# A change to a kernel

A Trainium2 kernel in raw Bass. Each change is traced through the code before it is run; then its result is given, and at the end why.

## The inputs

From the reference program:

~~~python
kernel_name = 'mk_adaln_ffn_d1_seqx_r2_032373'
_drawn_inputs = setup_inputs
def setup_inputs(seed: int=0):
    np.random.seed(seed)
    _w = jnp.asarray
    def _rec_inputs():
        import jax
        import jax.numpy as jnp
        _rk = jax.random.key(seed)
        x = -0.000125 + 0.9999 * jax.random.normal(jax.random.fold_in(_rk, 1), (2, 2048, 512), jnp.float32)
        _lenS = 2048 - jax.random.randint(jax.random.fold_in(_rk, 7), (2,), 0, max(1, 2048 // 4) + 1, jnp.int32)
        _lenS2 = 2048 - jax.random.randint(jax.random.fold_in(_rk, 8), (2,), 0, max(1, 2048 // 4) + 1, jnp.int32)
        cond_1024 = jax.random.uniform(jax.random.fold_in(_rk, 11), (2, 512), jnp.float32, 0.0, 0.999927)
        return (x, cond_1024)
    x, cond_1024 = _rec_inputs()
    def _L0_cond_setup():
        import jax, jax.numpy as jnp
        import numpy as np
        DT = 0.001
        key = jax.random.key(seed)
        k1, k2 = jax.random.split(key)
        inputs = jax.random.normal(k1, (16, 1024, 512), dtype=jnp.float32)
        initial_state = jax.random.uniform(k2, (16, 512), dtype=jnp.float32)
        return {'inputs': inputs, 'initial_state': initial_state}
    _L0_cond_all = _L0_cond_setup()
    _L0_cond_in = {k: v for k, v in _L0_cond_all.items() if k in ()}
    del _L0_cond_all
    def _L0_ffn_setup():
        import jax, jax.numpy as jnp
        import numpy as np
        B, S, D = (4, 1024, 512)
        N_EXPERTS, EXPERT_SIZE = (16, 128)
        WIDTH = N_EXPERTS * EXPERT_SIZE
        key = jax.random.key(seed)
        k_x, k_w1, k_w2, k_g = jax.random.split(key, 4)
        x = jax.random.normal(k_x, (B, S, D), dtype=jnp.float32)
        w1 = jax.random.normal(k_w1, (D, WIDTH), dtype=jnp.float32) / np.sqrt(D).astype(np.float32)
        b1 = jnp.zeros((WIDTH,), dtype=jnp.float32)
        w2 = jax.random.normal(k_w2, (WIDTH, D), dtype=jnp.float32) / np.sqrt(WIDTH).astype(np.float32)
        b2 = jnp.zeros((D,), dtype=jnp.float32)
        return {'x': x, 'w1': w1, 'b1': b1, 'w2': w2, 'b2': b2}
    _L0_ffn_all = _L0_ffn_setup()
    _L0_ffn_in = {k: v for k, v in _L0_ffn_all.items() if k in ('w1', 'b1', 'w2', 'b2')}
    del _L0_ffn_all
    return {'x': x, 'cond_1024': cond_1024, 'L0_ffn_w1': _L0_ffn_in['w1'], 'L0_ffn_b1': _L0_ffn_in['b1'], 'L0_ffn_w2': _L0_ffn_in['w2'], 'L0_ffn_b2': _L0_ffn_in['b2']}
def setup_inputs(seed=0):
    import zlib
    import numpy as np
    out = dict(_drawn_inputs(seed))
    spreads = {'L0_ffn_b1': (0.0, 0.8), 'L0_ffn_b2': (0.0, 0.8)}
    factors = {}
    for name, (base, spread) in spreads.items():
        noise = np.random.default_rng([zlib.crc32(name.encode()), seed]).standard_normal(out[name].shape)
        drawn = base * np.exp(spread * noise) if base else spread * noise
        out[name] = jnp.asarray(drawn.astype(out[name].dtype))
    for name, factor in factors.items():
        out[name] = (out[name] * factor).astype(out[name].dtype)
    return out
~~~

## The kernel

This version passes the check below. Parts that the changes do not touch are left out, as marked.

~~~python
from contextlib import ExitStack
import numpy as np
import concourse.bass as bass
from concourse import mybir
ALU = mybir.AluOpType
ACT = mybir.ActivationFunctionType
AXIS = mybir.AxisListType
F32 = mybir.dt.float32
BF16 = mybir.dt.bfloat16
I32 = mybir.dt.int32
P = 128
DT = 0.001
PER_DT = float(np.float32(1.0 / float(np.float32(DT))))
def spike_ffn(nc, x, x_turned, cond, cond_cols, w1, w_pairs, b1_cols, b2, out):
    B, S, D = x.shape
    F = w1.shape[1]
    BLK = S // P
    DC = D // P
    FC = F // P
    NE = B * DC
# ... lines 21 to 25 left out
    WQ = 4
# ... lines 27 to 40 left out
    with ExitStack() as ctx:
        def sb(name, shape, dt=F32):
            return ctx.enter_context(nc.sbuf_tensor(name, shape, dt))
        def sem(name):
            return ctx.enter_context(nc.semaphore(name))
# ... lines 46 to 48 left out
        w_sb = sb("w_sb", [P, FC, 2, D])
        w1_sb = sb("w1_sb", [P, DC, F])
        total_two = [sb(f"total_two{b}", [P, TH, D]) for b in range(B)]
        total = [sb(f"total{b}", [P, D]) for b in range(B)]
        block_sum = sb("block_sum", [P, B, DC, P + 1])
        under = [sb(f"under{b}", [P, DC, P]) for b in range(B)]
# ... lines 55 to 58 left out
        block_hot = [sb(f"block_hot{b}", [P, DC, P], BF16) for b in range(B)]
        block_hot_t = [sb(f"block_hot_t{b}", [P, DC, P], BF16) for b in range(B)]
        token_under = sb("token_under", [P, NE, BLK + 1], BF16)
        token_hot = sb("token_hot", [P, NE, BLK], BF16)
# ... lines 63 to 70 stand in the diff
        ones_b = sb("ones_b", [P, P], BF16)
        upper_b = sb("upper_b", [P, P], BF16)
        up_to = sb("up_to", [P, P])
        ones = sb("ones", [P, P])
        token_keep = sb("token_keep", [P, DC * BLK], BF16)
        b1_col = sb("b1_col", [P, FC])
        relu_b1 = sb("relu_b1", [P, FC])
        minus_relu_b1 = sb("minus_relu_b1", [P, FC])
        start_c = sb("start_c", [P, NE])
        goal = sb("goal", [P, 2, NE])
        half_ulp = sb("half_ulp", [P, 2, NE])
        start_t = sb("start_t", [P, 2, NE])
        below = sb("below", [P, 2, NE])
        theta_p = sb("theta_p", [P, 2, NE])
        theta_q = sb("theta_q", [P, 2, NE])
        theta_c = sb("theta_c", [P, 2, NE])
        theta = sb("theta", [P, 2, NE])
        theta_sum = sb("theta_sum", [P, 2, NE])
        part_i = sb("part_i", [P, 1], I32)
        strip_i = sb("strip_i", [P, 1], I32)
        strip_first = sb("strip_first", [P, 1])
        name_i = sb("name_i", [P, P + 1], I32)
        name_f = sb("name_f", [P, P + 1])
        block_name = name_f[:, 0:P]
        slot_name = name_f[:, 1:P + 1]
        sixteen_i = sb("sixteen_i", [P, NE], I32)
        sixteen_f = sb("sixteen_f", [P, NE])
# ... lines 98 to 111 stand in the diff
        none_far = sb("none_far", [P, 1])
        from_general = sb("from_general", [P, 1], I32)
        general_x = sb("general_x", [P, D])
# ... lines 115 to 125 stand in the diff
        w2_sb = w_sb[:, :, 1, :]
        hidden = [w_sb[:, m // 4, 0, m % 4 * P:(m % 4 + 1) * P] for m in range(FC)]
        table_row = [w_sb[:, 4 + c, 0, :] for c in range(DC)]
# ... lines 129 to 138 left out
        own_near = again[:, 9, :].bitcast(I32)
# ... lines 140 to 143 left out
        own_at_i = sb("own_at_i", [P, 1], I32)
        own_token = sb("own_token", [P, 1])
        is_last = sb("is_last", [P, 1])
        ps_turn = psum("ps_turn")
        ps_met = psum("ps_met")
        ps_small = psum("ps_small")
        ps_idle = psum("ps_idle")
        ps_table = [psum(f"ps_table{c}") for c in range(DC)]
# ... lines 152 to 165 stand in the diff
        const_ready = sem("const_ready")
        ones_ready = sem("ones_ready")
        pool_step = sem("pool_step")
        dve_step = sem("dve_step")
# ... lines 170 to 175 left out
        table_summed = sem("table_summed")
        table_rows_ready = sem("table_rows_ready")
# ... lines 178 to 180 left out
        sums_ready = sem("sums_ready")
# ... lines 182 to 185 left out
        sixteen_got = [sem(f"sixteen_got{b}") for b in range(B)]
# ... lines 187 to 190 left out
        tokens_counted = sem("tokens_counted")
        general_run = sem("general_run")
# ... lines 193 to 199 stand in the diff
        general_got = sem("general_got")
        odd_ready = sem("odd_ready")
        checks_summed = sem("checks_summed")
        redo_ready = sem("redo_ready")
        strip_first_ready = sem("strip_first_ready")
        strips_summed = sem("strips_summed")
# ... lines 206 to 215 stand in the diff
        row_ready = sem("row_ready")
        singles_scattered = sem("singles_scattered")
# ... lines 218 to 232 left out
        def over(ap, n):
            return ap.rearrange("p (t o) -> p t o", o=1).to_broadcast([P, ap.shape[1], n])
        def along(ap, m):
            return ap.rearrange("p (o k) -> p o k", o=1).to_broadcast([P, m, ap.shape[1]])
        def own(b):
            return slice(b * DC, (b + 1) * DC)
# ... lines 239 to 242 left out
        def _(sp):
            def load_pair(m):
                sp.dma_start(w_sb[:, m, :, :], w_pairs[m * P:(m + 1) * P, :, :]).then_inc(w_in[m], 16)
            def load_x(h):
                b, half = h // XH, h % XH
                tokens = slice(half * TH, (half + 1) * TH)
                sp.dma_start(x_sb[b][:, tokens, :], x_blk[b, :, tokens, :]).then_inc(x_in[b][half], 16)
            sp.dma_start(w_sb[:, 0, 0, :], w_pairs[0:P, 0, :]).then_inc(w_in[0], 16)
            sp.dma_start(w_sb[:, 0, 1, :], w_pairs[0:P, 1, :]).then_inc(w2_first_in, 16)
            load_pair(1)
            sp.dma_start(start_c[:, :], cond_cols).then_inc(start_in, 16)
# ... lines 254 to 267 left out
            load_x(14)
            load_x(15)
# ... lines 270 to 278 stand in the diff
            for b, q in ((0, 0), (0, 1), (0, 2), (0, 3), (1, 3), (1, 0), (1, 2), (1, 1)):
                store_idle(b, q)
            for b in range(B):
                sp.wait_ge(idle_stored[b], 16 * XQ)
            sp.wait_ge(singles_scattered, 16 * NE)
            sp.wait_ge(general_scattered, 16)
        @block.gpsimd
        def _(pool):
            steps = [0]
            def chain(ins):
                steps[0] += 1
                ins.then_inc(pool_step, 1)
                pool.wait_ge(pool_step, steps[0])
            chain(pool.memset(ones[:, :], 1.0))
            pool.sem_inc(ones_ready, 1)
# ... lines 294 to 296 left out
            pool.iota(part_i[:, :], pattern=[[1, 1]], base=0, channel_multiplier=1).then_inc(const_ready, 1)
            pool.iota(name_i[:, :], pattern=[[1, P + 1]], base=0, channel_multiplier=0).then_inc(const_ready, 1)
            pool.iota(sixteen_i[:, :], pattern=[[P * P, NE]], base=0, channel_multiplier=P).then_inc(const_ready, 1)
            pool.affine_select(out=up_to[:, :], in_=ones[:, :], compare_op=ALU.is_ge, fill=0.0, base=0,
# ... lines 301 to 304 left out
            pool.affine_select(out=ident_b[:, :], in_=ident_b[:, :], compare_op=ALU.not_equal, fill=1.0, base=0,
                               pattern=[[-1, P]], channel_multiplier=1).then_inc(const_ready, 1)
# ... lines 307 to 319 stand in the diff
                                        compute_op=ALU.add).then_inc(singles_scattered, 16)
            def add_idle(b, begin, end):
                for t in range(begin, end):
# ... lines 323 to 330 stand in the diff
            for b in range(B):
                if b == 1:
                    pool.wait_ge(general_listed, 1)
                    pool.indirect_dma_start(out=general_x[:, :], out_offset=None, in_=x_rows,
                                            in_offset=bass.IndirectOffsetOnAxis(ap=from_general[:, :], axis=0)
                                            ).then_inc(general_got, 16)
                pool.wait_ge(idle_stored[b], 16 * XQ)
                for c in range(DC):
                    col = b * DC + c
                    pool.wait_ge(table_rows_ready, c + 1)
                    add_row(to_single[:, col:col + 1], table_row[c])
# ... lines 342 to 344 left out
            pool.indirect_dma_start(out=out_rows, out_offset=bass.IndirectOffsetOnAxis(ap=to_general[:, :], axis=0),
                                    in_=new_row, in_offset=None, bounds_check=last_row, oob_is_err=False
                                    ).then_inc(general_scattered, 16)
# ... lines 348 to 353 stand in the diff
                    with pool.Fori(1, redo) as tile:
                        pool.wait_ge(again_at_ready, tile + b * BLK)
                        pool.sem_inc(passed, 1)
                        pool.indirect_dma_start(out=own_x, out_offset=None, in_=x_rows,
                                                in_offset=bass.IndirectOffsetOnAxis(ap=own_at_i[:, :], axis=0)
                                                ).then_inc(again_got, 16)
                        pool.wait_ge(again_row_ready, tile + b * BLK)
                        pool.sem_inc(passed, 1)
                        pool.indirect_dma_start(out=out_rows,
                                                out_offset=bass.IndirectOffsetOnAxis(ap=own_at_i[:, :], axis=0),
                                                in_=own_row, in_offset=None, bounds_check=last_row,
                                                oob_is_err=False).then_inc(again_scattered, 16)
                        pool.wait_ge(again_scattered, tile * 16 + b * BLK * 16)
                        pool.sem_inc(passed, 1)
                    pool.sem_inc(passed, 1)
                pool.sem_inc(passed, 1)
        @block.scalar
        def _(act):
            steps = [0]
            def chain(ins):
                steps[0] += 1
                ins.then_inc(act_step, 1)
                act.wait_ge(act_step, steps[0])
# ... lines 377 to 382 left out
            def copy_blocks(b):
                act.wait_ge(blocks_turned, b + 1)
                act.activation(block_hot_t[b][:, :, :], ps_small[:, :].rearrange("p (c k) -> p c k", c=DC),
                               ACT.Copy).then_inc(blocks_copied, 1)
            def copy_sums(b):
                act.wait_ge(blocks_compared, b + 1)
                act.activation(block_sum[:, b, :, 1:P + 1], ps_turn[:, :].rearrange("p (c k) -> p c k", c=DC),
                               ACT.Copy).then_inc(sums_ready, 1)
# ... lines 391 to 399 left out
            for m in range(2, FC):
                table_chunk(m, slice(0, D))
# ... lines 402 to 408 left out
            act.activation(idle_base[:, :], ps_idle[:, :], ACT.Copy).then_inc(strips_copied, 1)
            act.wait_ge(idle_summed, 1)
            act.activation(idle_row[:, :], ps_idle[:, :], ACT.Copy).then_inc(idle_copied, 1)
            copy_blocks(1)
            def relu_hidden(m, summed, count, ready):
# ... lines 414 to 423 stand in the diff
                for b in range(B):
                    with act.Fori(1, redo) as tile:
                        act.wait_ge(again_spk_turned, tile + b * BLK)
                        act.activation(spk_t[:, :, :], ps_small[:, :].rearrange("p (c k) -> p c k", c=DC),
                                       ACT.Copy).then_inc(again_spk_copied, 1)
                        for m in range(FC):
                            relu_hidden(m, again_hidden_summed, tile * FC + (b * BLK * FC - FC + m + 1),
                                        again_hidden_ready)
                    act.sem_inc(passed, 1)
                act.sem_inc(passed, 1)
            act.sem_inc(passed, 1)
        @block.vector
        def _(dve):
            steps = [0]
            def chain(ins):
                steps[0] += 1
                ins.then_inc(dve_step, 1)
                dve.wait_ge(dve_step, steps[0])
# ... lines 442 to 444 left out
            for n in range(2):
                dve.memset(goal[:, n, :], n + 1.0)
# ... lines 447 to 455 stand in the diff
                dve.tensor_scalar(minus_relu_b1[:, :], b1_col[:, :], -1.0, 0.0, ALU.mult, ALU.min).then_inc(b1_ready, 1)
                dve.wait_ge(w_in[0], 16)
                weights = table_hidden[:, 0, 0:P]
                chain(dve.tensor_scalar(weights, weights, PER_DT, b1_col[:, 0:1], ALU.mult, ALU.add))
# ... lines 460 to 462 left out
            def idle_by_hand(m):
# ... lines 464 to 467 left out
                step = dve.scalar_tensor_tensor(out=idle_part[:, :], in0=w2_sb[:, m, :], scalar=relu_b1[:, m:m + 1],
                                                in1=idle_part[:, :], op0=ALU.mult, op1=ALU.add)
# ... lines 470 to 473 left out
            def rise_levels():
# ... lines 475 to 478 left out
                dve.tensor_scalar(theta_p[:, :, :], below[:, :, :], -(1.0 - 2.0 ** -24), None, ALU.mult)
                chain(dve.tensor_scalar(theta_q[:, :, :], below[:, :, :], -1.0, None, ALU.mult))
                chain(dve.scalar_tensor_tensor(out=theta[:, :, :], in0=theta_q[:, :, :], scalar=2.0 ** -24 * (1 + 2.0 ** -10),
                                               in1=theta_q[:, :, :], op0=ALU.mult, op1=ALU.add))
                for guess in (theta_q, theta_p):
                    chain(dve.tensor_tensor(theta_c[:, :, :], guess[:, :, :], start_t[:, :, :], ALU.add))
                    chain(dve.tensor_tensor(theta_c[:, :, :], theta_c[:, :, :], goal[:, :, :], ALU.is_ge))
                    chain(dve.copy_predicated(theta[:, :, :], theta_c[:, :, :].bitcast(I32), guess[:, :, :]))
                chain(dve.tensor_scalar(theta_sum[:, :, :], theta[:, :, :], PER_DT, None, ALU.mult))
                chain(dve.tensor_scalar(theta_c[:, 0, :], theta[:, 0, :], 0.0, NEVER, ALU.is_le, ALU.mult))
                chain(dve.tensor_tensor(theta_sum[:, 0, :], theta_sum[:, 0, :], theta_c[:, 0, :], ALU.add))
# ... lines 490 to 495 stand in the diff
            def block_totals(b, begin, end):
                for h in range(begin, end):
# ... lines 498 to 507 left out
            def find_blocks(b):
                mine = own(b)
                dve.wait_ge(totals_summed, b + 1)
                chain(dve.tensor_tensor(under[b][:, :, :], ps_turn[:, :].rearrange("p (c k) -> p c k", c=DC),
                                        over(theta_sum[:, 0, mine], P), ALU.is_lt))
                dve.sem_inc(blocks_compared, 1)
                chain(dve.tensor_reduce(blocks_under[:, mine], under[b][:, :, :], AXIS.X, ALU.add))
                dve.scalar_tensor_tensor(out=sixteen_at[:, mine], in0=blocks_under[:, mine], scalar=float(P - 1),
                                         in1=sixteen_f[:, mine], op0=ALU.min, op1=ALU.add).then_inc(sixteen_listed, 1)
            def find_sums(b):
                mine = own(b)
                dve.wait_ge(sums_ready, b + 1)
                chain(dve.scalar_tensor_tensor(out=under[b][:, :, :], in0=under[b][:, :, :], scalar=DT,
                                               in1=block_sum[:, b, :, 1:P + 1], op0=ALU.mult, op1=ALU.mult))
                chain(dve.tensor_reduce(sum_at[:, mine], under[b][:, :, :], AXIS.X, ALU.max))
# ... lines 523 to 528 stand in the diff
                dve.wait_ge(sixteen_got[b], 16 * DC)
                chain(dve.tensor_scalar(flat, flat, 0.0, DT, ALU.max, ALU.mult))
                chain(dve.tensor_tensor_scan(climb[:, mine, :].rearrange("p e t -> p (e t)"), token_keep[:, :], flat, 0.0,
                                             ALU.mult, ALU.add))
                chain(dve.tensor_tensor(climb[:, mine, :], climb[:, mine, :], over(sum_at[:, mine], BLK), ALU.add))
                chain(dve.tensor_tensor(token_under[:, mine, 1:BLK], climb[:, mine, 0:BLK - 1],
                                        over(theta[:, 0, mine], BLK - 1), ALU.is_lt))
                chain(dve.tensor_tensor(token_hot[:, mine, :], token_under[:, mine, 0:BLK], token_under[:, mine, 1:BLK + 1],
                                        ALU.subtract))
                dve.sem_inc(token_ready, 1)
            def find_general(b):
                dve.wait_ge(tokens_counted, b + 1)
                chain(dve.tensor_scalar(many[b][:, :], ps_counts[b], 1.5, None, ALU.is_gt))
                chain(dve.tensor_tensor_scan(many_run[b][:, :], ones[:, 0:BLK], many[b][:, :], 0.0, ALU.mult, ALU.add))
                chain(dve.tensor_copy(grid[b][:, BLK:2 * BLK], ps_counts[b]))
                dve.sem_inc(general_run, 1)
            def number_general(b):
                dve.wait_ge(general_before, b + 1)
                chain(dve.scalar_tensor_tensor(out=grid[b][:, 0:BLK], in0=many_run[b][:, :], scalar=ps_before[b],
                                               in1=many[b][:, :], op0=ALU.add, op1=ALU.mult))
                dve.sem_inc(general_numbered, 1)
            def find_slots(b):
# ... lines 551 to 607 stand in the diff
                tokens = x_sb[b][:, begin:end, :]
                last = dve.tensor_tensor(tokens, tokens, along(ps_idle[:, :], end - begin), ALU.add)
                if end % TQ == 0:
                    last.then_inc(idle_added[b][end // TQ - 1], 1)
# ... lines 612 to 637 left out
            pick_blocks(1)
            find_general(0)
# ... lines 640 to 663 stand in the diff
            chain(dve.tensor_tensor(general_x[:, :], general_x[:, :], b2_row[:, :], ALU.add))
            dve.wait_ge(out_summed, 1)
            dve.tensor_tensor(new_row, ps_out[:, :], general_x[:, :], ALU.add).then_inc(row_ready, 1)
# ... lines 667 to 670 left out
            def round_down(to, sums):
                loop_chain(dve.tensor_copy(own_near, sums))
                loop_chain(dve.tensor_tensor(to, own_near, sums, ALU.is_gt))
                loop_chain(dve.tensor_tensor(to, own_near, to, ALU.subtract))
            def again_spikes(b, tile):
                dve.sem_inc(again_at_ready, 1)
# ... lines 677 to 687 left out
                dve.sem_inc(again_spk_ready, 1)
# ... lines 689 to 694 left out
                dve.sem_inc(again_row_ready, 1)
# ... lines 696 to 702 left out
            with dve.If(redo > 1):
                dve.wait_ge(again_init_in, 16)
                for b in range(B):
# ... lines 706 to 719 left out
                    dve.sem_inc(passed, 1)
                dve.sem_inc(passed, 1)
            dve.sem_inc(passed, 1)
        @block.tensor
        def _(pe):
# ... lines 725 to 728 left out
            def table_part(m, begin, end):
                if m == 0 and end == 1:
                    pe.wait_ge(first_columns_ready, 1)
                else:
                    pe.wait_ge(table_hidden_ready, parts_ready(m, end))
                if m == 0:
                    pe.wait_ge(w2_first_in, 16)
                for c in range(begin, end):
                    last = pe.matmul(ps_table[c][:, :], table_hidden[:, m, c * P:(c + 1) * P], w2_sb[:, m, :],
                                     start=(m == 0), stop=(m == FC - 1))
                if end == DC:
                    last.then_inc(table_summed, 1)
# ... lines 741 to 760 left out
            def sum_totals(b):
                pe.wait_ge(totals_ready, b + 1)
                if b > 0:
                    pe.wait_ge(sums_ready, b)
                else:
                    pe.wait_ge(const_ready, 4)
                for c in range(DC):
                    last = pe.matmul(ps_turn[:, c * P:(c + 1) * P], total[b][:, c * P:(c + 1) * P], up_to[:, :],
                                     start=True, stop=True)
                last.then_inc(totals_summed, 1)
            def turn_blocks(b):
# ... lines 772 to 776 left out
                for c in range(DC):
                    last = pe.matmul(ps_small[:, c * P:(c + 1) * P], block_hot[b][:, c, :], ident_b[:, :], start=True, stop=True)
                last.then_inc(blocks_turned, 1)
            def count_tokens(b):
                pe.wait_ge(token_ready, b + 1)
                for c in range(DC):
                    last = pe.matmul(ps_counts[b], block_hot[b][:, c, :], token_hot[:, b * DC + c, :],
                                     start=(c == 0), stop=(c == DC - 1))
                last.then_inc(tokens_counted, 1)
            def count_before(b):
                pe.wait_ge(general_run, b + 1)
                pe.wait_ge(const_ready, 7)
                last = pe.matmul(ps_before[b], upper_b[:, :], many_run[b][:, BLK - 1:BLK], start=True, stop=(b == 0))
                if b > 0:
                    last = pe.matmul(ps_before[b], ones_b[:, :], many_run[0][:, BLK - 1:BLK], start=False, stop=True)
                last.then_inc(general_before, 1)
            def give_back(b):
                pe.wait_ge(general_numbered, b + 1)
                pe.wait_ge(blocks_copied, b + 1)
# ... lines 796 to 810 stand in the diff
                        pe.wait_ge(ready, base + m - 1)
                    for c in range(DC):
                        last = pe.matmul(ps_hidden[m % 2][:, 0:P], w1_sb[:, c, m * P:(m + 1) * P],
                                         spk_t[:, c, :], start=(c == 0), stop=(c == DC - 1))
                    yield last
            def second_layer(ready, base):
                for m in range(FC):
                    pe.wait_ge(ready, base + m + 1)
                    last = pe.matmul(ps_out[:, :], hidden[m], w2_sb[:, m, :], start=(m == 0), stop=(m == FC - 1))
                return last
            pe.wait_ge(ones_ready, 1)
            for _ in range(WARM):
                pe.matmul(ps_small[:, 0:P], ones[:, :], ones[:, :], start=True, stop=True)
# ... lines 824 to 833 left out
            table_part(10, 0, 3)
            sum_totals(1)
            table_part(10, 3, DC)
            table_part(11, 0, 3)
            turn_blocks(0)
            table_part(11, 3, DC)
            count_tokens(0)
            add_strips(0, FC - BY_HAND + 1)
            count_before(0)
            table_part(12, 0, 1)
# ... lines 844 to 871 stand in the diff
                    for c in range(DC):
                        last = pe.transpose(ps_met[:, c * P:(c + 1) * P], block_sum[:, b, c, 1:P + 1], ident[:, :])
                    last.then_inc(again_turned, 1)
                    with pe.Fori(1, redo) as tile:
                        pe.wait_ge(again_spk_ready, tile + b * BLK)
                        for c in range(DC):
                            last = pe.transpose(ps_small[:, c * P:(c + 1) * P], own_spk[:, c * P:(c + 1) * P], ident[:, :])
                        last.then_inc(again_spk_turned, 1)
                        pe.wait_ge(again_spk_copied, tile + b * BLK)
                        base = tile * FC + (b * BLK * FC - FC)
                        for last in first_layer(again_hidden_ready, base):
                            last.then_inc(again_hidden_summed, 1)
                        second_layer(again_hidden_ready, base).then_inc(again_out_summed, 1)
                    pe.sem_inc(passed, 1)
                pe.sem_inc(passed, 1)
            pe.sem_inc(passed, 1)
def kernel(**inputs):
# ... lines 889 to 891 left out
    x, cond, w1, b1, w2, b2 = (np.asarray(inputs[n]) for n in (
        "x", "cond_1024", "L0_ffn_w1", "L0_ffn_b1", "L0_ffn_w2", "L0_ffn_b2"))
    B, S, D = x.shape
# ... lines 895 to 913 left out
~~~

## The check

Each version is built for the chip and then run in the instruction-level simulator with its race detector on. The run must end, and the outputs must be finite and agree with the reference within bounds. A version can fail by a data race, a semaphore race, a deadlock, NaN or inf, wrong values, a read of memory that it has not written, or a refusal by the build. The simulator fills memory that was never written with NaN and refuses most reads of bytes that still belong to an earlier tile.

## Change 1, to the kernel above

~~~diff
--- before.py
+++ after.py
@@ -63,8 +63,13 @@
         many = [sb(f"many{b}", [P, BLK]) for b in range(B)]
         many_run = [sb(f"many_run{b}", [P, BLK], BF16) for b in range(B)]
         grid = [sb(f"grid{b}", [P, 2 * BLK], BF16) for b in range(B)]
-        member = [sb(f"member{b}", [P, DC, P], BF16) for b in range(B)]
-        facts = sb("facts", [P, NE, 3], BF16)
+        member_run = [sb(f"member_run{b}", [P, DC], BF16) for b in range(B)]
+        place_hot = [sb(f"place_hot{b}", [P, DC, P], BF16) for b in range(B)]
+        facts_high = sb("facts_high", [P, NE, 3], BF16)
+        facts_low = sb("facts_low", [P, NE, 3], BF16)
+        w1_at = [sb(f"w1_at{b}", [P, 1], I32) for b in range(B)]
+        place_fact = [sb(f"place_fact{b}", [P, 2]) for b in range(B)]
+        place_slot = [sb(f"place_slot{b}", [P, P]) for b in range(B)]
         spk_t = sb("spk_t", [P, DC, P])
         ident = sb("ident", [P, P])
         ident_b = sb("ident_b", [P, P], BF16)
@@ -98,14 +103,13 @@
         blocks_under = sb("blocks_under", [P, NE])
         sum_at = sb("sum_at", [P, NE])
         sixteen_at = sb("sixteen_at", [P, NE], I32)
-        batch_row = sb("batch_row", [P, NE])
         rates = sb("rates", [P, NE, BLK])
         climb = sb("climb", [P, NE, BLK])
-        tokens_under = sb("tokens_under", [P, NE])
         slot_part = sb("slot_part", [P, DC, BLK])
         count_part = sb("count_part", [P, NE, BLK])
         met = sb("met", [P, NE])
-        slot = sb("slot", [P, NE])
+        is_member = sb("is_member", [P, NE])
+        place = sb("place", [P, NE])
         row_at = sb("row_at", [P, NE])
         not_single = sb("not_single", [P, NE])
         to_single = sb("to_single", [P, NE], I32)
@@ -115,11 +119,10 @@
         to_general = sb("to_general", [P, 1], I32)
         over_two = sb("over_two", [P, NE])
         under_zero = sb("under_zero", [P, NE])
-        checks = sb("checks", [P, 2])
+        checks = sb("checks", [P, 4])
         slot_count = sb("slot_count", [P, 1])
-        slot_place = sb("slot_place", [P, 2])
         slot_row = sb("slot_row", [P, 1])
-        crowd = sb("crowd", [P, 1])
+        crowd = sb("crowd", [P, 4])
         redo_f = sb("redo_f", [P, 1])
         redo_i = sb("redo_i", [P, 1], I32)
         table_hidden = w_sb[:, :, 0, :]
@@ -152,14 +155,18 @@
         ps_counts = [ps_met[:, b * BLK:(b + 1) * BLK] for b in range(B)]
         ps_before = [ps_met[:, 2 * BLK + b:2 * BLK + b + 1] for b in range(B)]
         ps_back = ps_met[:, 4 * BLK:4 * BLK + NE * 2 * BLK].rearrange("p (e k) -> p e k", e=NE)
-        ps_rows = ps_met[:, 4 * BLK + NE * 2 * BLK:4 * BLK + NE * 2 * BLK + 3]
+        ps_rows = ps_met[:, 4 * BLK + NE * 2 * BLK:4 * BLK + NE * 2 * BLK + 2]
+        ps_members = [ps_turn[:, b:b + 1] for b in range(B)]
+        ps_places = [ps_turn[:, (b + 1) * BLK:(b + 1) * BLK + 3] for b in range(B)]
+        w1_got_rows = [w1_sb[:, b, :] for b in range(B)]
         ps_hidden = [ps_turn, ps_small]
         ps_out = ps_table[0]
         ps_checks = ps_table[DC - 1]
         x_in = [[sem(f"x_in{b}_{h}") for h in range(XH)] for b in range(B)]
         w_in = [sem(f"w_in{m}") for m in range(FC)]
         w2_first_in = sem("w2_first_in")
-        w1_in = [sem(f"w1_in{i}") for i in range(WQ)]
+        w1_in = sem("w1_in")
+        w1_got = [sem(f"w1_got{b}") for b in range(B)]
         start_in = sem("start_in")
         b1_in = sem("b1_in")
         b2_in = sem("b2_in")
@@ -193,7 +200,12 @@
         general_before = sem("general_before")
         general_numbered = sem("general_numbered")
         given_back = sem("given_back")
-        members_ready = sem("members_ready")
+        members_counted = sem("members_counted")
+        members_before = sem("members_before")
+        places_ready = sem("places_ready")
+        places_summed = sem("places_summed")
+        places_listed = sem("places_listed")
+        slots_placed = sem("slots_placed")
         rows_summed = sem("rows_summed")
         singles_listed = sem("singles_listed")
         general_listed = sem("general_listed")
@@ -206,10 +218,8 @@
         strips_copied = sem("strips_copied")
         idle_summed = sem("idle_summed")
         idle_copied = sem("idle_copied")
-        adding = sem("adding")
         idle_added = [[sem(f"idle_added{b}_{q}") for q in range(XQ)] for b in range(B)]
         idle_stored = [sem(f"idle_stored{b}") for b in range(B)]
-        spk_ready = sem("spk_ready")
         hidden_summed = sem("hidden_summed")
         hidden_ready = sem("hidden_ready")
         out_summed = sem("out_summed")
@@ -270,9 +280,6 @@
             for m in range(11, FC):
                 load_pair(m)
             sp.dma_start(b2_row[:, :], b2.rearrange("(o d) -> o d", o=1).to_broadcast([P, D])).then_inc(b2_in, 16)
-            for i in range(WQ):
-                part = slice(i * (F // WQ), (i + 1) * (F // WQ))
-                sp.dma_start(w1_sb[:, :, part], w1.rearrange("(c p) f -> p c f", p=P)[:, :, part]).then_inc(w1_in[i], 16)
             def store_idle(b, q):
                 sp.wait_ge(idle_added[b][q], 1)
                 sp.dma_start(out_blk[b, :, piece(q), :], x_sb[b][:, piece(q), :]).then_inc(idle_stored[b], 16)
@@ -307,13 +314,18 @@
             pool.affine_select(out=upper_b[:, :], in_=ones_b[:, :], compare_op=ALU.is_gt, fill=0.0, base=0,
                                pattern=[[1, P]], channel_multiplier=-1).then_inc(const_ready, 1)
             last_row = pool.to_reg(ROWS - 1)
-            for b in range(B):
+            def get_sixteens(b):
                 pool.wait_ge(sixteen_listed, b + 1)
                 for c in range(DC):
                     col = b * DC + c
                     pool.indirect_dma_start(out=rates[:, col, :], out_offset=None, in_=x_sixteen,
                                             in_offset=bass.IndirectOffsetOnAxis(ap=sixteen_at[:, col:col + 1], axis=0)
                                             ).then_inc(sixteen_got[b], 16)
+            def get_w1(b):
+                pool.wait_ge(places_listed, b + 1)
+                pool.indirect_dma_start(out=w1_got_rows[b], out_offset=None, in_=w1,
+                                        in_offset=bass.IndirectOffsetOnAxis(ap=w1_at[b][:, :], axis=0)
+                                        ).then_inc(w1_got[b], 16)
             def add_row(to, row):
                 pool.indirect_dma_start(out=out_rows, out_offset=bass.IndirectOffsetOnAxis(ap=to, axis=0),
                                         in_=row, in_offset=None, bounds_check=last_row, oob_is_err=False,
@@ -323,8 +335,11 @@
                     last = pool.tensor_tensor(x_sb[b][:, t, :], x_sb[b][:, t, :], idle_row[:, :], ALU.add)
                     if t % TQ == TQ - 1:
                         last.then_inc(idle_added[b][t // TQ], 1)
+            get_sixteens(0)
+            get_sixteens(1)
+            get_w1(0)
             pool.wait_ge(idle_copied, 1)
-            pool.wait_ge(adding, 1)
+            get_w1(1)
             add_idle(1, 12, 16)
             add_idle(1, 8, 12)
             pool.wait_ge(singles_listed, 1)
@@ -348,6 +363,7 @@
             with pool.If(redo > 1):
                 pool.wait_ge(singles_scattered, 16 * NE)
                 pool.wait_ge(general_scattered, 16)
+                pool.dma_start(w1_sb[:, :, :], w1.rearrange("(c p) f -> p c f", p=P)).then_inc(w1_in, 16)
                 pool.dma_start(own_init, cond.rearrange("(o b) d -> o b d", o=1).to_broadcast([P, B, D])).then_inc(
                     again_init_in, 16)
                 for b in range(B):
@@ -414,10 +430,12 @@
                 act.wait_ge(summed, count)
                 act.activation(hidden[m], ps_hidden[m % 2][:, 0:P], ACT.Relu,
                                bias=b1_col[:, m:m + 1], scale=PER_DT).then_inc(ready, 1)
+            act.wait_ge(table_summed, FC)
+            act.activation(table_row[0], ps_table[0][:, :], ACT.Copy).then_inc(table_rows_ready, 1)
             for m in range(FC):
                 relu_hidden(m, hidden_summed, m + 1, hidden_ready)
-                if 1 <= m <= DC:
-                    act.activation(table_row[m - 1], ps_table[m - 1][:, :], ACT.Copy).then_inc(table_rows_ready, 1)
+                if 1 <= m < DC:
+                    act.activation(table_row[m], ps_table[m][:, :], ACT.Copy).then_inc(table_rows_ready, 1)
             act.wait_ge(redo_ready, 1)
             redo = redo_count(act)
             with act.If(redo > 1):
@@ -447,9 +465,11 @@
                 dve.memset(half_ulp[:, n, :], (n + 1.0) * 2.0 ** -25)
             dve.memset(token_under[:, :, 0:1], 1.0)
             dve.memset(token_under[:, :, BLK:BLK + 1], 0.0)
-            dve.memset(facts[:, :, 0:1], 1.0)
+            dve.memset(facts_low[:, :, 1:2], 0.0)
+            for c in range(DC):
+                dve.memset(facts_high[:, :, 0:1].rearrange("p (b c) o -> p b c o", b=B)[:, :, c:c + 1, :], float(c * P))
             for b in range(B):
-                dve.memset(batch_row[:, own(b)], float(b * S))
+                dve.memset(place_fact[b][:, 0:1], 1.0)
             chain(dve.memset(block_sum[:, :, :, 0:1], 0.0))
             def first_columns():
                 dve.wait_ge(b1_in, 16)
@@ -490,6 +510,7 @@
             def names():
                 dve.wait_ge(const_ready, 3)
                 chain(dve.tensor_copy(name_f[:, :], name_i[:, :]))
+                chain(dve.tensor_copy(facts_low[:, :, 0:1].rearrange("p e o -> p (e o)"), part_i[:, :].to_broadcast([P, NE])))
                 chain(dve.tensor_copy(sixteen_f[:, :], sixteen_i[:, :]))
                 chain(dve.tensor_scalar(strip_i[:, :], part_i[:, :], STRIP - 1, None, ALU.bitwise_and))
                 dve.tensor_scalar(strip_first[:, :], strip_i[:, :], 0.0, None, ALU.is_equal).then_inc(strip_first_ready, 1)
@@ -523,6 +544,8 @@
             def pick_blocks(b):
                 dve.tensor_tensor(block_hot[b][:, :, :], over(blocks_under[:, own(b)], P), along(block_name, DC),
                                   ALU.is_equal).then_inc(blocks_picked, 1)
+                chain(dve.tensor_scalar(facts_high[:, own(b), 2:3].rearrange("p e o -> p (e o)"), blocks_under[:, own(b)],
+                                        float(BLK), float(b * S), ALU.mult, ALU.add))
             def find_tokens(b):
                 mine = own(b)
                 flat = rates[:, mine, :].rearrange("p e t -> p (e t)")
@@ -551,57 +574,62 @@
                 mine = own(b)
                 dve.wait_ge(given_back, b + 1)
                 chain(dve.tensor_tensor(slot_part[:, :, :], ps_back[:, mine, 0:BLK], token_hot[:, mine, :], ALU.mult))
-                chain(dve.tensor_reduce(slot[:, mine], slot_part[:, :, :], AXIS.X, ALU.add))
-            def first_spikes():
-                chain(dve.tensor_tensor(spk_t[:, :, :], over(slot[:, own(0)], P), along(slot_name, DC), ALU.is_equal))
-            def second_spikes():
-                for c in range(DC):
-                    last = dve.scalar_tensor_tensor(out=spk_t[:, c, :], in0=slot_name, scalar=slot[:, DC + c:DC + c + 1],
-                                                    in1=spk_t[:, c, :], op0=ALU.is_equal, op1=ALU.add)
-                    if c < DC - 1:
-                        last.then_inc(dve_step, 1)
-                steps[0] += DC - 1
-                last.then_inc(spk_ready, 1)
+                with nc.allow_low_precision(reason="whole numbers that the type holds"):
+                    chain(dve.tensor_reduce(facts_high[:, mine, 1:2].rearrange("p e o -> p (e o)"), slot_part[:, :, :],
+                                            AXIS.X, ALU.add))
+            def count_members(b):
+                mine = own(b)
+                chain(dve.tensor_scalar(is_member[:, mine], facts_high[:, mine, 1:2].rearrange("p e o -> p (e o)"), 0.5, None,
+                                        ALU.is_gt))
+                chain(dve.tensor_tensor_scan(member_run[b][:, :], ones[:, 0:DC], is_member[:, mine], 0.0, ALU.mult, ALU.add))
+                dve.sem_inc(members_counted, 1)
+                with nc.allow_low_precision(reason="whole numbers that the type holds"):
+                    chain(dve.tensor_reduce(facts_low[:, mine, 2:3].rearrange("p e o -> p (e o)"),
+                                            token_under[:, mine, 1:BLK], AXIS.X, ALU.add))
+            def place_members(b):
+                mine = own(b)
+                dve.wait_ge(members_before, b + 1)
+                chain(dve.scalar_tensor_tensor(out=place[:, mine], in0=member_run[b][:, :], scalar=ps_members[b],
+                                               in1=is_member[:, mine], op0=ALU.add, op1=ALU.mult))
+                chain(dve.tensor_tensor(place_hot[b][:, :, :], over(place[:, mine], P), along(slot_name, DC), ALU.is_equal))
+                dve.sem_inc(places_ready, 1)
+            def list_places(b):
+                dve.wait_ge(places_summed, b + 1)
+                dve.tensor_copy(w1_at[b][:, :], ps_places[b][:, 0:1]).then_inc(places_listed, 1)
+                dve.tensor_copy(place_fact[b][:, 1:2], ps_places[b][:, 2:3])
+                dve.tensor_scalar(place_slot[b][:, :], slot_name, ps_places[b][:, 1:2], None, ALU.is_equal).then_inc(
+                    slots_placed, 1)
             def list_singles():
                 chain(dve.tensor_tensor(count_part[:, :, :], ps_back[:, :, BLK:2 * BLK], token_hot[:, :, :], ALU.mult))
                 chain(dve.tensor_reduce(met[:, :], count_part[:, :, :], AXIS.X, ALU.add))
-                chain(dve.tensor_reduce(tokens_under[:, :], token_under[:, :, 1:BLK], AXIS.X, ALU.add))
-                chain(dve.scalar_tensor_tensor(out=row_at[:, :], in0=blocks_under[:, :], scalar=float(BLK),
-                                               in1=tokens_under[:, :], op0=ALU.mult, op1=ALU.add))
+                chain(dve.tensor_tensor(row_at[:, :], facts_high[:, :, 2:3].rearrange("p e o -> p (e o)"),
+                                        facts_low[:, :, 2:3].rearrange("p e o -> p (e o)"), ALU.add))
                 chain(dve.tensor_scalar(not_single[:, :], met[:, :], 1.0, FAR, ALU.not_equal, ALU.mult))
-                chain(dve.tensor_tensor(row_at[:, :], row_at[:, :], batch_row[:, :], ALU.add))
                 dve.tensor_tensor(to_single[:, :], row_at[:, :], not_single[:, :], ALU.add).then_inc(singles_listed, 1)
-            def find_members():
-                for b in range(B):
-                    chain(dve.tensor_tensor(member[b][:, :, :], over(slot[:, own(b)], P), along(slot_name, DC), ALU.is_equal))
-                    chain(dve.tensor_scalar(facts[:, own(b), 1:2].rearrange("p e o -> p (e o)"), blocks_under[:, own(b)],
-                                            float(b * P), None, ALU.add))
-                chain(dve.tensor_copy(facts[:, :, 2:3].rearrange("p e o -> p (e o)"), tokens_under[:, :]))
-                dve.sem_inc(members_ready, 1)
             def find_odd():
                 dve.tensor_tensor(over_two[:, :].rearrange("p (b c) -> p b c", b=B), block_sum[:, :, :, P],
                                   theta_sum[:, 1, :].rearrange("p (b c) -> p b c", b=B), ALU.is_ge)
-                chain(dve.tensor_scalar(under_zero[:, :], start_c[:, :], 0.0, None, ALU.is_lt))
-                chain(dve.tensor_tensor(over_two[:, :], over_two[:, :], under_zero[:, :], ALU.add))
-                chain(dve.tensor_reduce(checks[:, 1:2], over_two[:, :], AXIS.X, ALU.add))
+                chain(dve.tensor_scalar(under_zero[:, :], start_c[:, :], 0.0, float(2 * P), ALU.is_lt, ALU.mult))
+                chain(dve.scalar_tensor_tensor(out=over_two[:, :], in0=over_two[:, :], scalar=float(2 * P), in1=under_zero[:, :],
+                                               op0=ALU.mult, op1=ALU.add))
+                chain(dve.tensor_reduce(checks[:, 3:4], over_two[:, :], AXIS.X, ALU.add))
             def count_crowd():
                 chain(dve.tensor_tensor(checks[:, 0:1], many_run[0][:, BLK - 1:BLK], many_run[1][:, BLK - 1:BLK], ALU.add))
+                for b in range(B):
+                    chain(dve.tensor_copy(checks[:, b + 1:b + 2], member_run[b][:, DC - 1:DC]))
                 dve.sem_inc(odd_ready, 1)
             def list_general():
                 dve.wait_ge(rows_summed, 1)
                 chain(dve.tensor_scalar(slot_count[:, :], ps_rows[:, 0:1], 1.0, None, ALU.max))
                 chain(dve.reciprocal(slot_count[:, :], slot_count[:, :]))
-                chain(dve.tensor_scalar(slot_place[:, :], ps_rows[:, 1:3], slot_count[:, 0:1], None, ALU.mult))
+                chain(dve.tensor_scalar(slot_row[:, :], ps_rows[:, 1:2], slot_count[:, 0:1], None, ALU.mult))
                 chain(dve.tensor_scalar(none_far[:, :], ps_rows[:, 0:1], 0.5, FAR, ALU.is_lt, ALU.mult))
-                chain(dve.scalar_tensor_tensor(out=slot_row[:, :], in0=slot_place[:, 0:1], scalar=float(BLK),
-                                               in1=slot_place[:, 1:2], op0=ALU.mult, op1=ALU.add))
                 dve.tensor_copy(from_general[:, :], slot_row[:, :])
                 dve.tensor_tensor(to_general[:, :], slot_row[:, :], none_far[:, :], ALU.add).then_inc(general_listed, 1)
             def judge():
                 dve.wait_ge(checks_summed, 1)
-                chain(dve.tensor_scalar(crowd[:, :], ps_checks[:, 0:1], P + 0.5, None, ALU.is_gt))
-                chain(dve.tensor_tensor(redo_f[:, :], ps_checks[:, 1:2], crowd[:, :], ALU.add))
-                chain(dve.tensor_scalar(redo_f[:, :], redo_f[:, :], 0.5, float(BLK), ALU.is_gt, ALU.mult))
+                chain(dve.tensor_scalar(crowd[:, :], ps_checks[:, 0:4], P + 0.5, float(BLK), ALU.is_gt, ALU.mult))
+                chain(dve.tensor_reduce(redo_f[:, :], crowd[:, :], AXIS.X, ALU.max))
                 dve.tensor_scalar(redo_i[:, :], redo_f[:, :], 1.0, None, ALU.add).then_inc(redo_ready, 1)
             def add_idle(b, begin, end):
                 dve.wait_ge(idle_copied, 1)
@@ -640,24 +668,26 @@
             find_sums(1)
             number_general(0)
             find_slots(0)
-            first_spikes()
+            count_members(0)
+            place_members(0)
             find_tokens(1)
+            list_places(0)
             find_general(1)
             number_general(1)
             find_slots(1)
-            second_spikes()
-            dve.sem_inc(adding, 1)
+            count_members(1)
+            place_members(1)
+            list_places(1)
             add_idle(0, 0, 4)
             add_idle(0, 4, 8)
             add_idle(0, 8, 12)
+            list_singles()
             add_idle(0, 12, 16)
-            list_singles()
-            find_members()
-            add_idle(1, 0, 4)
             find_odd()
             count_crowd()
+            add_idle(1, 0, 4)
+            add_idle(1, 4, 8)
             list_general()
-            add_idle(1, 4, 8)
             judge()
             dve.wait_ge(general_got, 16)
             dve.wait_ge(b2_in, 16)
@@ -796,15 +826,41 @@
                 for c in range(DC):
                     last = pe.matmul(ps_back[:, b * DC + c, :], block_hot_t[b][:, c, :], grid[b][:, :], start=True, stop=True)
                 last.then_inc(given_back, 1)
+            def count_members(b):
+                pe.wait_ge(members_counted, b + 1)
+                pe.wait_ge(sums_ready, B)
+                pe.matmul(ps_members[b], upper_b[:, :], member_run[b][:, DC - 1:DC], start=True, stop=True).then_inc(
+                    members_before, 1)
+            def sum_places(b):
+                pe.wait_ge(places_ready, b + 1)
+                for facts in (facts_high, facts_low):
+                    for c in range(DC):
+                        last = pe.matmul(ps_places[b], place_hot[b][:, c, :], facts[:, b * DC + c, :],
+                                         start=(facts is facts_high and c == 0), stop=(facts is facts_low and c == DC - 1))
+                last.then_inc(places_summed, 1)
             def sum_rows():
-                pe.wait_ge(members_ready, 1)
-                for e in range(NE):
-                    last = pe.matmul(ps_rows, member[e // DC][:, e % DC, :], facts[:, e, :], start=(e == 0), stop=(e == NE - 1))
+                pe.wait_ge(singles_listed, 1)
+                for b in range(B):
+                    last = pe.matmul(ps_rows, place_slot[b][:, :], place_fact[b][:, :], start=(b == 0), stop=(b == B - 1))
                 last.then_inc(rows_summed, 1)
+            def general_first(m):
+                if m >= 2:
+                    pe.wait_ge(hidden_ready, m - 1)
+                for b in range(B):
+                    last = pe.matmul(ps_hidden[m % 2][:, 0:P], w1_got_rows[b][:, m * P:(m + 1) * P], place_slot[b][:, :],
+                                     start=(b == 0), stop=(b == B - 1))
+                last.then_inc(hidden_summed, 1)
+            def general_second(m):
+                if m == 0:
+                    pe.wait_ge(table_rows_ready, 1)
+                pe.wait_ge(hidden_ready, m + 1)
+                last = pe.matmul(ps_out[:, :], hidden[m], w2_sb[:, m, :], start=(m == 0), stop=(m == FC - 1))
+                if m == FC - 1:
+                    last.then_inc(out_summed, 1)
             def sum_checks():
                 pe.wait_ge(odd_ready, 1)
                 pe.wait_ge(table_rows_ready, DC)
-                pe.matmul(ps_checks[:, 0:2], ones[:, :], checks[:, :], start=True, stop=True).then_inc(checks_summed, 1)
+                pe.matmul(ps_checks[:, 0:4], ones[:, :], checks[:, :], start=True, stop=True).then_inc(checks_summed, 1)
             def first_layer(ready, base):
                 for m in range(FC):
                     if m >= 2:
@@ -844,28 +900,39 @@
             join_strips()
             give_back(0)
             turn_blocks(1)
-            table_part(12, 1, DC)
+            table_part(12, 1, 2)
+            count_members(0)
+            table_part(12, 2, 3)
+            sum_places(0)
+            table_part(12, 3, DC)
             count_tokens(1)
             table_part(13, 0, 1)
             count_before(1)
             table_part(13, 1, 2)
             give_back(1)
-            table_part(13, 2, DC)
+            table_part(13, 2, 3)
+            count_members(1)
+            table_part(13, 3, DC)
+            sum_places(1)
             table_chunk(14)
             table_chunk(15)
-            pe.wait_ge(spk_ready, 1)
-            for i in range(WQ):
-                pe.wait_ge(w1_in[i], 16)
-            for m, last in enumerate(first_layer(hidden_ready, 0)):
-                last.then_inc(hidden_summed, 1)
-                if m == 11:
+            pe.wait_ge(slots_placed, B)
+            for b in range(B):
+                pe.wait_ge(w1_got[b], 16)
+            general_first(0)
+            general_first(1)
+            for m in range(FC):
+                general_second(m)
+                if m + 2 < FC:
+                    general_first(m + 2)
+                if m == 5:
                     sum_rows()
-            sum_checks()
-            second_layer(hidden_ready, 0).then_inc(out_summed, 1)
+                    sum_checks()
             pe.wait_ge(redo_ready, 1)
             redo = redo_count(pe)
             with pe.If(redo > 1):
                 pe.wait_ge(row_ready, 1)
+                pe.wait_ge(w1_in, 16)
                 for b in range(B):
                     for c in range(DC):
                         pe.transpose(ps_turn[:, c * P:(c + 1) * P], block_sum[:, b, c, 0:P], ident[:, :])
~~~

### Trace

1. The diff, in order.
   - Buffers: `member` and `facts` become `member_run`, `place_hot`, `facts_high`, `facts_low`, `w1_at`, `place_fact` and `place_slot`. `batch_row`, `tokens_under`, `slot` and `slot_place` go. `is_member` and `place` come. `checks` and `crowd` widen to 4.
   - PSUM: `ps_rows` narrows to 2. `ps_members` takes `ps_turn` columns 0 and 1, `ps_places` columns 16:19 and 32:35.
   - Semaphores: one `w1_in`, new `w1_got`, the member/place group and `slots_placed`. `adding`, `spk_ready` and `members_ready` go.
   - SP: the w1 load goes. Pool: `get_sixteens`, `get_w1`, and a w1 load inside the redo.
   - ACT: `table_row[0]` is copied first, after `table_summed` 16.
   - DVE: facts, member counting, placing, listing, new checks, new order.
   - PE: `count_members`, `sum_places`, `general_first`/`general_second`, with `sum_rows` and `sum_checks` at m == 5.

2. Are all bytes of the facts written before `sum_places`? `facts_high` column 0 is memset to c*128 for each c. Column 2 comes from `pick_blocks`, column 1 from `find_slots`. `facts_low` column 1 is memset 0, column 0 is copied from `part_i` in `names`, column 2 is reduced in `count_members`. All precede the `places_ready` increment, and the last writers are chained.

3. Does bf16 hold them? 0, 128, 256 and 384 are exact, and so is p up to 127. The row base is 16*k for batch 0, at most 2048. For batch 1 it is 2048+16*k; from 2048 to 4096 bf16 steps by 16, so it is exact. Slots up to 256 are exact. Token counts reach 15. The reductions to bf16 stand under `nc.allow_low_precision`; the scan to bf16 has the same form as `many_run`.

4. Place arithmetic. `is_member` is slot > 0.5. With flags 1,0,1,0, the run is 1,1,2,2. `upper_b` keeps i-k>0, so `ps_members` is the exclusive prefix over partitions. With prefix 5 the places are 6,0,7,0. Against `slot_name` 1..128 each member gets one place and a non-member none. An empty place sums to w1 row 0, slot 0, row 0. Slot 0 matches no name, so its `place_slot` row is zero, multiplied by finite w1 data. The gather fills all 128 rows of `w1_sb[:, b, :]` with 2048 values, index at most 511, so no unwritten byte is read.

5. Capacity: could more than 128 members in a batch arise? Mean rate is about 0.4*0.001, so about 0.82 of 512 channels cross, roughly 420 over 2048 tokens. About 18% share a token: some 76 members per batch. If 128 were passed, `checks` columns 1 and 2 exceed P+0.5 and the redo runs. Column 3 is scaled by 256, so one odd channel also trips 128.5.

6. `ps_turn` conflicts. PE `count_members(0)` waits `sums_ready` 2. That follows ACT's copy for b=1, which follows `blocks_compared` 2 from DVE, so both readers are done. DVE reads `ps_members[0]` in a chained instruction before `places_ready`, and PE writes `ps_places[0]` only after it. `count_members(1)` on PE needs `members_counted` 2, which DVE raises after `list_places(0)` and chained work; DVE is strict FIFO by the Trainium skill's PSUM page. `general_first(0)` waits `slots_placed` 2, after the last read of `ps_places[1]`. No overlap.

7. Accumulation bits: by the same Trainium skill page, PSUM, a starting matmul clears bits of the whole bank on the 32-partition quadrants its output touches. `sum_places` starts only at high, c=0, and its eight matmuls run without another `ps_turn` matmul between them. `general_first` runs two matmuls, b=0 and b=1, together. `ps_out`, `ps_rows` and `ps_checks` are in banks `ps_table[0]`, `ps_met` and `ps_table[3]`, so the long `ps_out` group is not cleared.

8. Deadlock walk. DVE `place_members(0)` needs PE `count_members(0)`. PE before that needs `turn_blocks(1)`, served by `pick_blocks(1)`, earlier on DVE. `sums_ready` 2 was already awaited in `find_sums(1)`. PE `sum_places(0)` needs `places_ready` 1, then `count_tokens(1)` needs `find_tokens(1)`. That needs `sixteen_got[1]`, issued by Pool before `get_w1(0)`. DVE `list_places(0)` needs only `sum_places(0)`. Round b=1 follows in the same order: PE `give_back(1)`, DVE count, PE count, DVE place, PE `sum_places(1)`, DVE list. No cycle.

9. Hidden pipeline. ACT waits `table_summed` 16; each `table_part` ending at DC raises one. `table_chunk` is left out, and 16 chunks are what FC implies. ACT copies `table_row[0]` into `w_sb[:,4,0,:]`, whose PE readers are over by then. `hidden[m]` lies in rows 0..3. m=0: relu raises ready to 1. PE `general_second(0)` waits rows 1 and ready 1, and `general_first(2)` waits ready 1, so `ps_turn` has been read. Middle, m=5: firsts up to 7 are issued; ACT reaches `table_rows_ready` 4 after m=3, so `sum_checks` is free. Last, m=15: no first follows, and `out_summed` rises. `general_first(1)` writes `ps_small`, whose last copy is covered by `blocks_copied` 2 in `give_back(1)`.

10. `sum_rows` waits `singles_listed`, the end of DVE's reads of `ps_back` in the same bank. DVE `list_general` waits `rows_summed`, then reads. `place_fact` col 1 is written before the `slots_placed` increment on the same FIFO engine. `find_odd` and `count_crowd` precede `list_general`, so PE's wait on `odd_ready` does not depend on what PE owes.

11. With `adding` gone, does Pool's `add_idle(1, …)` race DVE reads of `x_sb[1]`? `get_w1(1)` waits `places_listed` 2, raised after all DVE block totals, and Pool's adds stand after it. Closed.

12. Redo: Pool reloads `w1_sb` after `general_scattered`, hence after `row_ready` and `out_summed`, so the gathered rows have been read. PE waits `w1_in` 16 there.

13. Operands: scalars `ps_members` and `ps_places` are PSUM pointers beside SBUF tensors; no DVE instruction has two PSUM tensors. fp32 pairs with fp32 and bf16 with bf16 in every new matmul. The new row value is row sum times reciprocal of count, below 4096, error far under half. SBUF grows about 1.1 KiB, mostly `place_slot`; the total cannot be formed. Semaphores grow by 2.

14. Weighing: no fault was met. The riskiest new access is reuse of `ps_turn` for small sums amid the pipeline; `pe.wait_ge(sums_ready, B)`, the `places_ready` and `members_counted` waits and `pe.wait_ge(slots_placed, B)` close it. The remaining doubt is SBUF space and left-out lines. The forecast is a pass.

Verdict before the run: it passes the check (chance of passing: 82 in 100).

### Result

The version passed the check.

## Why change 1 passed

A near version read memory that it had not written, or went out of bounds:

~~~text
RuntimeError: Attempt to read data for sbuf tensor facts_low (id: 38) accessed memory that's partially uninitialized
~~~

From that version to this one:

~~~diff
--- before.py
+++ after.py
@@ -511,4 +511,5 @@
                 dve.wait_ge(const_ready, 3)
                 chain(dve.tensor_copy(name_f[:, :], name_i[:, :]))
+                chain(dve.tensor_copy(facts_low[:, :, 0:1].rearrange("p e o -> p (e o)"), part_i[:, :].to_broadcast([P, NE])))
                 chain(dve.tensor_copy(sixteen_f[:, :], sixteen_i[:, :]))
                 chain(dve.tensor_scalar(strip_i[:, :], part_i[:, :], STRIP - 1, None, ALU.bitwise_and))
~~~

The easiest place to break was `facts_low`, a new `[P, NE, 3]` buffer with three separate writers. `dve.memset(facts_low[:, :, 1:2], 0.0)` fills column 1, and the reduce in DVE's `count_members` fills column 2. Column 0, the partition number inside each chunk, comes only from `chain(dve.tensor_copy(facts_low[:, :, 0:1]..., part_i[:, :].to_broadcast([P, NE])))` in `names`.

PE's `sum_places` passes all three columns, `facts[:, b * DC + c, :]`, to the matmul. The near version lacked just that copy, and its message names `facts_low` as "partially uninitialized". The reader is likely that matmul, since it is the printed read covering column 0; the message names no instruction.

With the copy present, `dve.wait_ge(const_ready, 3)` covers the iota of `part_i`. The copy is chained, and DVE raises `places_ready` later on its own queue, before PE reads.

The deciding rule is the check's refusal of unwritten bytes, shown by the message; who writes the bytes comes from the code. On a chip the missing copy would leave stale data in column 0 and so wrong w1 row numbers (not run).

The small sums in the reused `ps_turn` bank are kept right by `pe.wait_ge(sums_ready, B)`, the `places_ready` and `members_counted` waits and `pe.wait_ge(slots_placed, B)`.

The trace in hindsight. The forecast was right. Step 2 decided it: it names a writer for each column of `facts_high` and `facts_low`, including the copy from `part_i` in `names`, which is exactly the line the near version lacked. Steps 6 to 9 close the bank reuse, the accumulation bits and the waits.



Step 9 rested on the left-out body of `table_chunk` for the `table_summed` count of 16, and step 13 could form no SBUF total. The pass settles both for this build, along with step 5's estimate only so far as the outputs agreed; whether the redo ran is not shown.

To carry over. When a buffer of facts is split into new column groups and a matmul reads every column, list the writer of each column under its new name and check that it precedes the semaphore the matmul waits on.
